# A change to a kernel

A Trainium2 kernel in raw Bass. Each change is traced through the code before it is run; then its result is given, and at the end why.

## The inputs

From the reference program:

~~~python
kernel_name = 'mk_xattn_ffn_d4_seqx_r8_470f25'
~~~

The reference program's inputs, by name, type and shape:

~~~text
x: float32 [4, 512, 128]
ctx_1024: float32 [4, 77, 128]
mask_Bx1xSxS2_ik0: int32 [4, 1, 512, 77]
mask_Bx1xS2_bk0: bool [4, 1, 77]
mask_BxSxS2_ik1: int32 [4, 512, 77]
L0_xattn_Wq: float32 [16, 128, 8]
L0_xattn_Wk: float32 [16, 128, 8]
L0_xattn_Wv: float32 [16, 128, 8]
L0_xattn_out_w: float32 [128, 128]
L0_xattn_out_b: float32 [128]
L0_xattn_coupling: float32 [16]
L0_ffn_fast_b: float32 [16, 16]
L0_ffn_w_fc: float32 [512, 128]
L0_ffn_w_proj: float32 [128, 512]
L0_ffn_u: float32 [512, 16]
L0_ffn_v: float32 [16, 128]
L0_ffn_gate: float32 []
L1_xattn_Wq: float32 [1024, 128]
L1_xattn_Wk: float32 [1024, 128]
L1_xattn_Wv: float32 [1024, 128]
L1_xattn_Wo: float32 [128, 1024]
L1_xattn_bo: float32 [128]
L1_ffn_We: float32 [8, 128, 128]
L1_ffn_be: float32 [8, 128]
L1_ffn_Wg: float32 [128, 8]
L1_ffn_bg: float32 [8]
L2_xattn_Wq: float32 [128, 128]
L2_xattn_Wk: float32 [128, 128]
L2_xattn_Wv: float32 [128, 128]
L2_xattn_Wp: float32 [128, 128]
L2_xattn_bp: float32 [128]
L2_ffn_ln_g: float32 [128]
L2_ffn_ln_b: float32 [128]
L2_ffn_attn_w: float32 [128, 128]
L2_ffn_attn_b: float32 [128]
L2_ffn_gate_w: float32 [128, 8]
L2_ffn_w1: float32 [8, 128, 512]
L2_ffn_b1: float32 [8, 512]
L2_ffn_w2: float32 [8, 512, 128]
L2_ffn_b2: float32 [8, 128]
L2_ffn_next_w: float32 [128, 128]
L2_ffn_next_b: float32 [128]
L3_xattn_wq: float32 [128, 128]
L3_xattn_wk: float32 [128, 128]
L3_xattn_wv: float32 [128, 128]
L3_xattn_w_out: float32 [128, 128]
L3_ffn_attn_nw: float32 [128]
L3_ffn_attn_nb: float32 [128]
L3_ffn_wg: float32 [128, 8]
L3_ffn_inter_w: float32 [8, 128, 512]
L3_ffn_inter_b: float32 [8, 512]
L3_ffn_output_w: float32 [8, 512, 128]
L3_ffn_output_b: float32 [8, 128]
L3_ffn_res_inter_w: float32 [128, 512]
L3_ffn_res_inter_b: float32 [512]
L3_ffn_res_output_w: float32 [512, 128]
L3_ffn_res_output_b: float32 [128]
L3_ffn_res_coef: float32 [128, 2]
~~~

## The kernel

This version passes the check below. Parts that the changes do not touch are left out, as marked.

~~~python
import math
from contextlib import ExitStack
import numpy as np
import concourse.bass as bass
from concourse import mybir
F32 = mybir.dt.float32
BF16 = mybir.dt.bfloat16
I32 = mybir.dt.int32
U32 = mybir.dt.uint32
U8 = mybir.dt.uint8
ALU = mybir.AluOpType
ACT = mybir.ActivationFunctionType
AX = mybir.AxisListType
P = 128
NB = 4
NT = 4
NTOK = NB * NT * P
CK = 77
NE = 8
FF = 512
NC = FF // P
# ... lines 22 to 38 left out
        self.sem = ctx.enter_context(nc.semaphore(name))
# ... lines 40 to 42 left out
    def plan(self, phase, per, reps=1):
        self.base[phase] = (self.total, per)
        self.total += per * reps
    def after(self, phase, j=0, b=0):
        base, per = self.base[phase]
        return b * per + (base + j + 1)
# ... lines 49 to 51 left out
        self.full = Event(nc, ctx, name + "_full")
        self.drained = Event(nc, ctx, name + "_drained", credit=1)
    def plan(self, phase, per, reps=1):
        self.full.plan(phase, per, reps)
        self.drained.plan(phase, per, reps)
    def wait_empty(self, pe, phase, j=0, b=0):
        pe.wait_ge(self.drained.sem, self.drained.after(phase, j - 1, b))
    def wait_full(self, eng, phase, j=0, b=0):
        eng.wait_ge(self.full.sem, self.full.after(phase, j, b))
    def wait_drained(self, eng, phase, j=0, b=0):
        eng.wait_ge(self.drained.sem, self.drained.after(phase, j, b))
# ... lines 63 to 68 left out
def four_layers(nc, a, out):
    ctx = ExitStack()
    with ctx:
        def sb(name, shape, dt=F32):
            return ctx.enter_context(nc.sbuf_tensor(name, shape, dt))
        def event(name, credit=0):
            return Event(nc, ctx, name, credit)
        S = [Bank(nc, ctx, f"scores{i}") for i in range(3)]
        TB = [Bank(nc, ctx, f"probsT{i}") for i in range(2)]
        O = Bank(nc, ctx, "mixed")
        X = Bank(nc, ctx, "transposed")
        Y = Bank(nc, ctx, "result")
        BANKS = S + TB + [O, X, Y]
        x = sb("x", [P, NB * NT, P])
        xn = sb("xn", [P, NT, P])
        z = sb("z", [P, NT, P])
        xnT = sb("xnT", [P, NT * P])
        stats = sb("stats", [P, NT, 6])
        mv = sb("mv", [P, NT, 2])
        ve = sb("ve", [P, NT])
        rstd = sb("rstd", [P, NT])
        stats_z = sb("stats_z", [P, NT, 6])
        mv_z = sb("mv_z", [P, NT, 2])
        ve_z = sb("ve_z", [P, NT])
        rstd_z = sb("rstd_z", [P, NT])
        minus_half = sb("minus_half", [P, NT])
        eps5 = sb("eps5", [P, NT])
        eps12 = sb("eps12", [P, NT])
# ... lines 97 to 102 left out
        hT = sb("hT", [P, NC, 512])
        ident = sb("ident", [P, P])
# ... lines 105 to 114 left out
        GB = sb("GB", [P, NB, H16, CK])
# ... lines 116 to 165 left out
        wgc = sb("wgc", [P, NE + 2])
        cols3 = sb("cols3", [P, 2 + NC])
# ... lines 168 to 177 left out
        gbf = GB[:, :, :, :].rearrange("p b h k -> p (b h k)")
# ... lines 179 to 195 left out
        loaded = {}
        for n in ("x", "const", "w0", "ctx", "mask1", "mask3", "ffn0", "attn1", "ffn1", "attn2", "ffn2", "attn3", "small3", "ffn3"):
            loaded[n] = event("loaded_" + n)
# ... lines 199 to 206 left out
        passed = event("passed")
        pool_passed = event("pool_passed")
        mv_ready = event("mv_ready")
# ... lines 210 to 215 stand in the diff
        den_ready = event("den_ready")
        scaled_ready = event("scaled_ready")
        square_ready = [event(f"square_ready{c}") for c in range(NC)]
# ... lines 219 to 221 left out
        x_done = event("x_done")
# ... lines 223 to 230 left out
        base_added = event("base_added")
# ... lines 232 to 243 left out
        def load(eng, group, dst, src, **kw):
            loads[group] += 16
            eng.dma_start(dst, src, **kw).then_inc(loaded[group].sem, 16)
        ATT = {
# ... lines 248 to 253 left out
        def plan_norm(L):
            for e in (stats_ready, mv_ready, ve_ready, rstd_ready):
                e.plan(L, 2 if L in ("L2f", "L3f") else 1, NB)
            xn_ready.plan(L, 1, NB)
            if L in ("L2f", "L3f"):
                z_ready.plan(L, 1, NB)
        def plan_attention(L):
            c = ATT[L]
            plan_norm(L)
            if c["H"] == 2:
# ... lines 264 to 268 left out
                x_done.plan(L, 1, NB)
# ... lines 270 to 274 left out
            max_ready.plan(L, 3 if c["bias"] else 1, NB * NT)
            exp_ready.plan(L, NT, NB)
            den_ready.plan(L, 2 if c["fold"] else 1, NB * NT)
            if c["fold"]:
# ... lines 279 to 285 stand in the diff
            return None if i == 0 else LAYERS[i - 1]
        INNER = {"L2f", "L3f"}
        def ln_stats_dve(dve, L, b, j=0, stats=stats, mv=mv):
            if j == 0:
                p = prev_of(L, b)
                if p is None:
                    dve.wait_ge(loaded["x"].sem, 16)
                else:
                    dve.wait_ge(x_done.sem, x_done.after(p, 0, b))
            else:
                dve.wait_ge(xn_ready.sem, xn_ready.after(L, 0, b))
            for t in range(NT):
                last = dve.bn_stats(stats[:, t, :], x[:, b * NT + t, :] if j == 0 else xn[:, t, :])
            last.then_inc(stats_ready.sem, 1)
            dve.wait_ge(stats_ready.sem, stats_ready.after(L, j, b))
            dve.sem_inc(passed.sem, 1)
            for t in range(NT):
                last = dve.bn_aggr(mv[:, t, :], stats[:, t, :])
            last.then_inc(mv_ready.sem, 1)
        def ln_rstd_pool(pool, L, b, j=0, mv=mv, ve=ve, rstd=rstd):
            eps = eps12 if (L == "L3f" and j == 1) else eps5
            pool.wait_ge(mv_ready.sem, mv_ready.after(L, j, b))
            pool.tensor_tensor(ve[:, :], mv[:, :, 1], eps[:, :], ALU.add).then_inc(ve_ready.sem, 1)
            pool.wait_ge(ve_ready.sem, ve_ready.after(L, j, b))
            pool.tensor_tensor(rstd[:, :], ve[:, :], minus_half[:, :], ALU.pow).then_inc(rstd_ready.sem, 1)
        def ln_apply_dve(dve, L, b, j=0, mv=mv, rstd=rstd):
            dve.wait_ge(rstd_ready.sem, rstd_ready.after(L, j, b))
            if j == 0:
                wait_xn_free(dve, L, b)
            src = (lambda t: x[:, b * NT + t, :]) if j == 0 else (lambda t: xn[:, t, :])
            dst, ev = (xn, xn_ready) if j == 0 else (z, z_ready)
            for t in range(NT):
                last = dve.tensor_scalar(dst[:, t, :], src(t), mv[:, t, 0:1], rstd[:, t:t + 1],
                                         ALU.subtract, ALU.mult)
            last.then_inc(ev.sem, 1)
        def wait_xn_free(dve, L, b):
            xt = XT_UNIT[L]
            if isinstance(b, int) and b == 0:
# ... lines 324 to 330 left out
        def front_dve(dve, L, b):
            for j in range(2 if L in INNER else 1):
                ln_stats_dve(dve, L, b, j)
                ln_apply_dve(dve, L, b, j)
        def front_pool(pool, L, b):
            for j in range(2 if L in INNER else 1):
                ln_rstd_pool(pool, L, b, j)
        def early_norm(eng, name, L):
            i = LAYERS.index(L) + 1
            if i == len(LAYERS) or name not in ("dve", "pool"):
# ... lines 341 to 351 stand in the diff
            for t in range(NT):
                last = pe.transpose(X.t[:, t * P:(t + 1) * P], xn[:, t, :], ident[:, :])
            last.then_inc(X.full.sem, 1)
        def front_act(act, L, b, free=None):
            X.wait_full(act, L, XT_UNIT[L], b)
            if free is not None:
                free(act)
            act.activation(xnT[:, :], X.t[:, :], ACT.Copy).then_inc(X.drained.sem, 1)
        def scores_pe(pe, L, b, t, banks=(0, 1, 2)):
# ... lines 361 to 363 left out
            lhs = xnT[:, t * P:(t + 1) * P]
            for j in banks:
# ... lines 366 to 369 left out
                if c["mask"] is not None:
                    pe.matmul(o, identb[:, :], spread(c["mask"][:, b * NT + t, :], 1, h1 - h0),
                              start=True, stop=False)
                pe.matmul(o, lhs, c["G"][:, b, h0:h1, :], start=c["mask"] is None, stop=True)\
                    .then_inc(S[j].full.sem, 1)
        def shift_dve(dve, L, b, t):
# ... lines 376 to 385 left out
            if c["bias"]:
                dve.tensor_tensor(m, m, head_bias[:, :], ALU.add).then_inc(max_ready.sem, 1)
                dve.wait_ge(max_ready.sem, max_ready.after(L, k * t + 1, 0) + b * (k * NT))
                dve.tensor_tensor(m, m, head_bias[:, :], ALU.subtract).then_inc(max_ready.sem, 1)
                dve.wait_ge(max_ready.sem, max_ready.after(L, k * t + 2, 0) + b * (k * NT))
            for bk, h0, h1 in parts:
                dve.tensor_tensor(prob[:, t, h0 * CK:h1 * CK].rearrange("p (h k) -> p h k", k=CK),
                                  bk.t[:, 0:(h1 - h0) * CK].rearrange("p (h k) -> p h k", k=CK),
                                  spread(m[:, h0:h1], 2, CK), ALU.subtract).then_inc(bk.drained.sem, 1)
        def exp_act(act, L, b, t):
            c = ATT[L]
            S[2].wait_drained(act, L, t, b)
            act.activation(prob[:, t, :], prob[:, t, :], ACT.Exp, scale=c["scale"]).then_inc(exp_ready.sem, 1)
# ... lines 399 to 455 left out
        def probT_act(act, L, b, t, units=(0,)):
# ... lines 457 to 468 left out
        def mixed_dve(dve, L, b, t):
            c = ATT[L]
            if c["fold"]:
                bk, u = (O, Y)[t % 2], t // 2
                bk.wait_full(dve, L, u, b)
                ins = dve.tensor_tensor(x[:, b * NT + t, :], x[:, b * NT + t, :], bk.t[:, 0:P], ALU.add)
# ... lines 475 to 483 left out
                              spread(r, 2, dv), ALU.mult).then_inc(O.drained.sem, 1)
        def tail_transposes_pe(pe, L, b, done=NT - 1):
            O.wait_drained(pe, L, done, b)
# ... lines 487 to 495 stand in the diff
        def tail_project_pe(pe, L, b, unit=NT):
            c = ATT[L]
            O.wait_drained(pe, L, unit, b)
            for t in range(NT):
                last = pe.matmul(Y.t[:, t * P:(t + 1) * P], mixT[:, t * P:(t + 1) * P], c["wout"],
                                 start=c["row"] is None and t == 0, stop=t == NT - 1, skip_group_check=True)
            last.then_inc(Y.full.sem, 1)
        def tail_act(act, L, b, unit=NT):
            O.wait_full(act, L, unit, b)
            act.activation(mixT[:, :], O.t[:, :], ACT.Copy).then_inc(O.drained.sem, 1)
        def tail_dve(dve, L, b):
            if ATT[L]["fold"]:
                dve.wait_ge(Y.drained.sem, Y.drained.after(L, 1, b))
# ... lines 509 to 521 stand in the diff
                if front is not None:
                    front_pe(eng, L, front)
                if ahead is not None:
# ... lines 525 to 533 stand in the diff
                mix_pe(eng, L, b, t)
            elif name == "act":
                probT_act(eng, L, b, t, (0, 1))
                if front is not None:
# ... lines 538 to 543 stand in the diff
            elif name == "dve":
                if before is not None:
# ... lines 546 to 551 stand in the diff
                    if t < NT - 1:
                        normalise_dve(eng, L, b, t + 1)
                    elif ahead is not None:
                        normalise_dve(eng, L, b + 1, 0)
                if ahead is not None:
# ... lines 557 to 567 stand in the diff
                    elif ahead is not None:
                        normalise_pool(eng, L, b + 1, 0)
        def prepared_pe(pe, L):
            for bk in BANKS:
                if "prep" + L in bk.drained.base:
                    bk.wait_drained(pe, "prep" + L, bk.drained.base["prep" + L][1] - 1)
        def run_attention16(eng, name, L):
            fold = ATT[L]["fold"]
# ... lines 576 to 581 left out
            if fold and name in ("dve", "pool"):
                (normalise_dve if name == "dve" else normalise_pool)(eng, L, 0, 0)
            if L == "L1x" and name != "pool":
                {"pe": folded_values_pe, "act": folded_values_act, "dve": folded_values_dve}[name](eng)
            if L == "L3x" and name in ("pe", "act"):
                for part in range(5, PREP03_PARTS):
                    {"pe": prep03_pe, "act": prep03_act}[name](eng, L, part)
# ... lines 589 to 616 stand in the diff
            if i == 0:
                X.wait_drained(pe, L, 0, b)
            bk = S[i]
            bk.wait_empty(pe, L, 0, b)
            for u in range(2):
                t = 2 * i + u
                o = bk.t[:, u * 2 * CK:(u + 1) * 2 * CK]
                if t == 0:
                    pe.matmul(o, ident[:, :], spread(causal[:, :], 1, 2), start=True, stop=False)
                last = pe.matmul(o, xnT[:, t * P:(t + 1) * P], G2[:, b, :, :], start=t != 0, stop=True)
            last.then_inc(bk.full.sem, 1)
        def pair_shift_dve(dve, b, i):
# ... lines 629 to 634 left out
            dve.tensor_tensor(prob[:, i, 0:4 * CK].rearrange("p (q k) -> p q k", k=CK), v, spread(m, 2, CK),
                              ALU.subtract).then_inc(S[i].drained.sem, 1)
# ... lines 637 to 751 left out
        def prep03_pe(pe, L, part):
# ... lines 753 to 755 left out
            if part == 0:
                X.wait_empty(pe, ph_, 0)
                if first:
                    pe.wait_ge(made.sem, MADE)
                    pe.wait_ge(loaded["ctx"].sem, 16)
                    for b in range(NB):
                        last = pe.transpose(X.t[:, b * CK:(b + 1) * CK], ctx_tok[:, b, :], ident[0:CK, 0:CK])
                else:
                    pe.wait_ge(loaded["attn3"].sem, LOADS["attn3"])
# ... lines 765 to 767 left out
                if first:
                    pe.wait_ge(loaded["w0"].sem, LOADS["w0"])
                    O.wait_empty(pe, ph_, 0)
                    pe.transpose(O.t[:, 0:P], w0[:, 0, :], ident[:, :]).then_inc(O.full.sem, 1)
# ... lines 772 to 824 left out
        def prep03_dve(dve, L, part):
            ph_ = "prep" + L
            if 1 <= part <= NB:
# ... lines 828 to 832 left out
                if b == NB - 1:
                    dve.wait_ge(dve_prep.sem, dve_prep.after(ph_, NB - 1))
                    dve.sem_inc(Y.drained.sem, 1)
# ... lines 836 to 858 left out
        def prep1_pe(pe):
            L = "prepL1x"
            pe.wait_ge(loaded["attn1"].sem, LOADS["attn1"])
# ... lines 862 to 930 left out
        def prep1_dve(dve):
            L = "prepL1x"
            dve.wait_ge(loaded["mask1"].sem, LOADS["mask1"])
# ... lines 934 to 963 left out
        def prep2_pe(pe):
            L = "prepL2x"
            pe.wait_ge(loaded["attn2"].sem, LOADS["attn2"])
# ... lines 967 to 974 left out
            for h, (bk, src) in enumerate(((S[0], Y), (S[1], O))):
                src.wait_drained(pe, L)
# ... lines 977 to 1015 left out
        mean, scale, hi, lo = wsc[:, 0, 0:5], wsc[:, 0, 8:13], wsc[:, 1, 0:5], wsc[:, 1, 8:13]
        def ternary_scales_dve(dve):
            dve.wait_ge(loaded["ffn0"].sem, LOADS["ffn0"])
# ... lines 1019 to 1058 left out
        def prep_ffn0_pe(pe):
            L = "prepL0f"
            pe.wait_ge(loaded["ffn0"].sem, LOADS["ffn0"])
# ... lines 1062 to 1097 left out
        def proj_pe(pe, L, b, w, row, ready, halfway=None):
# ... lines 1099 to 1111 left out
        def x_rows(b):
            return x[:, b * NT:(b + 1) * NT, :] if isinstance(b, int) else x[:, bass.ds(b * NT, NT), :]
        def add_result_dve(dve, L, b):
# ... lines 1115 to 1118 left out
            dve.sem_inc(x_done.sem, 1)
        def run_ffn0(eng, name):
            L = "L0f"
            def squares(b, chunks):
                for c in chunks:
                    FC_BANKS[c].wait_drained(eng, L, 0, b)
                    eng.tensor_tensor(hT[:, c, :], hT[:, c, :], hT[:, c, :], ALU.mult).then_inc(square_ready[c].sem, 1)
            if name == "act":
                eng.wait_ge(zeroed.sem, 16)
            def relus(b):
                for c, bk in enumerate(FC_BANKS):
                    bk.wait_full(eng, L, 0, b)
                    eng.activation(hT[:, c, :], bk.t[:, :], ACT.Relu).then_inc(bk.drained.sem, 1)
# ... lines 1132 to 1168 left out
        WHOLE = NB * NT
# ... lines 1170 to 1172 left out
        for key, dims in (("xnT", (NB, 512)), ("weighted", (2, 4, P)), ("odd", (2, P)), ("sums", (NT, P)),
                          ("lg", (WHOLE, NE)), ("ex", (WHOLE, NE)), ("second", (WHOLE, NE)), ("top", (WHOLE, 8)),
                          ("index", (WHOLE, 8)), ("indexf", (WHOLE, 8)), ("gates", (WHOLE, NE)), ("gs", (4, WHOLE))):
# ... lines 1176 to 1201 left out
        def run_ffn1(eng, name):
# ... lines 1203 to 1210 left out
            def keep_xnT_act(b):
                X.wait_full(eng, L, 0, b)
                eng.activation(f1["xnT"][:, bass.ds(b, 1), :].squeeze(1), X.t[:, :], ACT.Copy)
                eng.activation(xnT[:, :], X.t[:, :], ACT.Copy).then_inc(X.drained.sem, 1)
            def logits_dve(b):
                O.wait_full(eng, L, 0, b)
                d = f1["lg"][:, b * NT:(b + 1) * NT, :] if isinstance(b, int) else f1["lg"][:, bass.ds(b * NT, NT), :]
                eng.tensor_tensor(d, O.t[:, 0:NT * NE].rearrange("p (t e) -> p t e", t=NT),
                                  spread(bg1[:, :], 1, NT), ALU.add).then_inc(O.drained.sem, 1)
            def gates_dve():
# ... lines 1221 to 1226 left out
                lg_, ex_, second, top, index, indexf, gs_ = (f1[i] for i in (
# ... lines 1228 to 1269 left out
            def stage_act(b, half):
                src = f1["xnT"][:, b, :] if isinstance(b, int) else f1["xnT"][:, bass.ds(b, 1), :].squeeze(1)
                c = slice(256 * half, 256 * half + 256)
                eng.activation(mixT[:, c], src[:, c], ACT.Copy).then_inc(lhs_ready.sem, 1)
            def weigh_act(b, t):
# ... lines 1275 to 1277 left out
                for e in range(4):
                    last = eng.activation(f1["weighted"][:, t % 2, e, :], bk.t[:, e * P:(e + 1) * P], ACT.Copy,
                                          scale=gsel[:, t, 4 + e:5 + e])
                last.then_inc(bk.drained.sem, 1)
            def sum_pool(b, t):
# ... lines 1283 to 1288 left out
                if t == 0:
                    eng.wait_ge(x_done.sem, x_done.after(L, 0, b - 1))
# ... lines 1291 to 1296 left out
            def weigh_dve(b, t):
# ... lines 1298 to 1303 left out
                eng.scalar_tensor_tensor(xt, part(0), g(0), xt, ALU.mult, ALU.add).then_inc(chain.sem, 1)
# ... lines 1305 to 1309 left out
                eng.scalar_tensor_tensor(odd, part(3), g(3), odd, ALU.mult, ALU.add).then_inc(bk.drained.sem, 1)
            def select_dve(b):
                src = gates1[:, b * NT:(b + 1) * NT, :] if isinstance(b, int) else gates1[:, bass.ds(b * NT, NT), :]
                eng.tensor_copy(gsel[:, :, :], src).then_inc(selected.sem, 1)
            def finish_dve(b):
                eng.wait_ge(pool_sum.sem, pool_sum.after(L, 3 * NT - 1, b))
                eng.tensor_tensor(x_rows(b), x_rows(b), f1["sums"], ALU.add).then_inc(base_added.sem, 1)
                eng.wait_ge(base_added.sem, base_added.after(L, 0, b))
# ... lines 1318 to 1375 left out
            else:
# ... lines 1377 to 1382 left out
                if name == "act":
# ... lines 1384 to 1387 left out
                    eng.activation(f1["ex"], f1["lg"], ACT.Exp).then_inc(gate_exp.sem, 1)
# ... lines 1389 to 1404 left out
        def run_ffn2(eng, name):
            L = "L2f"
            def front(b):
                if name == "pe":
                    front_pe(eng, L, b)
                    eng.wait_ge(z_ready.sem, z_ready.after(L, 0, b))
# ... lines 1411 to 1461 left out
            def last_linear(b):
# ... lines 1463 to 1472 left out
                elif name == "act":
                    Y.wait_full(eng, L, 0, b)
                    if b:
                        eng.wait_ge(x_done.sem, x_done.after(L, 0, b - 1))
                    eng.activation(gout[:, :], Y.t[:, :], ACT.Gelu).then_inc(Y.drained.sem, 1)
                elif name == "dve":
                    Y.wait_drained(eng, L, 0, b)
                    eng.tensor_tensor(x_rows(b), x_rows(b), gout[:, :].rearrange("p (t d) -> p t d", t=NT), ALU.add)\
                        .then_inc(x_done.sem, 1)
            if name == "pe":
                eng.wait_ge(loaded["ffn2"].sem, LOADS["ffn2"])
            if name == "act":
                eng.wait_ge(loaded["ffn2"].sem, LOADS["ffn2"])
            if name == "dve":
                eng.wait_ge(loaded["ffn2"].sem, LOADS["ffn2"])
            if name in ("pe", "act"):
                front(0)
            attn_linear(0)
            hidden(0, 0)
            if name in ("dve", "pool"):
                front(1)
            for b in range(NB):
                for t in range(NT - 1):
                    hidden(b, t + 1)
                    if t == 2 and b < NB - 1 and name in ("pe", "act"):
                        front(b + 1)
# ... lines 1499 to 1502 left out
                if name in ("dve", "pool") and b < NB - 2:
                    front(b + 2)
                elif b == NB - 2:
                    early_norm(eng, name, L)
                down(b, NT - 1)
                last_linear(b)
# ... lines 1509 to 1526 stand in the diff
            res_exp.plan(L, 1)
            TB[1].plan("place", 1)
            for bk in FC_BANKS + [Y]:
# ... lines 1530 to 1532 left out
                bk.plan("experts", NE // 2)
            O.plan("experts", NE // 2)
            Y.plan("experts", NE // 2)
            for bk in FC_BANKS + [Y]:
# ... lines 1537 to 1559 stand in the diff
            pool.wait_ge(z_ready.sem, z_ready.after(L, 0, b))
            pool.sem_inc(pool_passed.sem, 1)
            pool.tensor_tensor(dst, z[:, :, :], spread(nw_all, 1, NT), ALU.mult).then_inc(normed_ready.sem, 1)
            pool.wait_ge(normed_ready.sem, normed_ready.after(L, 0, b))
            pool.sem_inc(pool_passed.sem, 1)
# ... lines 1565 to 1615 stand in the diff
                            .then_inc(bk.full.sem, 1)
                    proj_pe(eng, ph, u, res_w2, 4, lambda pe, u_, c: FC_BANKS[c].wait_drained(pe, ph, 0, u_))
                elif name == "act":
                    for c, bk in enumerate(FC_BANKS):
                        bk.wait_full(eng, ph, 0, u)
                        eng.activation(hT[:, c, :], bk.t[:, :], ACT.Gelu_apprx_tanh, bias=cols3[:, 2 + c:3 + c])\
                            .then_inc(bk.drained.sem, 1)
                elif name == "dve":
                    Y.wait_full(eng, ph, 0, u)
                    for t in range(NT):
                        g = b * NT + t
                        xt = x[:, g, :]
                        ins = eng.scalar_tensor_tensor(xt, Y.t[:, t * P:(t + 1) * P],
                                                       coef0[:, g:g + 1] if isinstance(b, int)
                                                       else coef0[:, bass.ds(g, 1)], xt, ALU.mult, ALU.add)
# ... lines 1631 to 1644 left out
            elif name == "act":
                eng.wait_ge(res_step.sem, res_step.after(L, 3))
                eng.activation(f3["ex"], f3["lg"], ACT.Exp).then_inc(res_exp.sem, 1)
            elif name == "dve":
# ... lines 1649 to 1654 left out
                def step(ins):
                    nonlocal m
                    m += 1
# ... lines 1658 to 1664 stand in the diff
                for g in range(WHOLE):
                    last = eng.max(top[:, g, :], lg_[:, g, 0:NE])
                k(last)
                for g in range(WHOLE):
                    last = eng.max_index(index[:, g, :].bitcast(U32), top[:, g, :], lg_[:, g, 0:NE])
                k(last)
                k(eng.tensor_copy(expert_of, index[:, :, 0].bitcast(U32)))
                k(eng.tensor_tensor(chosen, spread(iota8[:, :], 1, WHOLE), spread(expert_of, 2, NE), ALU.is_equal))
# ... lines 1673 to 1676 left out
                step(eng.tensor_reduce(place, counted, AX.X, ALU.add))
                step(eng.tensor_scalar(kept, place, float(CAP), None, ALU.is_lt))
                step(eng.scalar_tensor_tensor(slot, expert_of, float(CAP), place, ALU.mult, ALU.add))
                step(eng.tensor_scalar(dropped, kept, -float(2 * NTOK), float(2 * NTOK), ALU.mult, ALU.add))
                step(eng.tensor_tensor(slot_put, slot, dropped, ALU.add))
                step(eng.tensor_tensor(slot_get, slot, kept, ALU.mult))
                eng.wait_ge(res_exp.sem, res_exp.after(L))
                k(eng.tensor_reduce(gs_[:, 0, :], ex_[:, :, 0:NE], AX.X, ALU.add))
# ... lines 1685 to 1703 left out
            if name != "pool":
                eng.wait_ge(loaded["ffn3"].sem, LOADS["ffn3"])
# ... lines 1706 to 1747 left out
            elif name == "dve":
                for e in range(NE):
                    bo = tile_out(e)
                    bo.wait_full(eng, "experts", e // 2)
                    eng.tensor_tensor(expert_out[:, 2 * e:2 * e + 2, :], bo.t[:, 0:256].rearrange("p (j d) -> p j d", j=2),
                                      spread(out_b_all[:, e, :], 1, 2), ALU.add).then_inc(bo.drained.sem, 1)
# ... lines 1754 to 1761 left out
            if name == "dve":
                Y.wait_drained(eng, "L3f late")
                for b in range(NB):
# ... lines 1765 to 1769 left out
                    last.then_inc(x_done.sem, 1)
        def route_constants_pool(pool):
            pool.wait_ge(x_done.sem, x_done.after("L2f", 0, NB - 1))
# ... lines 1773 to 1778 left out
        LOADS = {}
# ... lines 1780 to 1798 left out
        def start_pe(pe):
            for i in range(WAVES):
                if i == 0:
                    pe.wait_ge(loaded["const"].sem, LOADS["const"])
# ... lines 1803 to 1813 left out
        def start_dve(dve):
            dve.memset(ph[:, 0:1], 0.0).then_inc(phase_d.sem, 1)
            dve.memset(ones16[:, :], 1.0)
            dve.wait_ge(loaded["const"].sem, LOADS["const"])
# ... lines 1818 to 1862 left out
        def _(sp):
# ... lines 1864 to 1911 left out
            if len(LAYERS) > 7:
                sp.wait_ge(x_done.sem, x_done.after("L2f", 0, NB - 1))
# ... lines 1914 to 1927 left out
                sp.wait_ge(x_done.sem, x_done.after("L3x", 0, NB - 1))
# ... lines 1929 to 1939 left out
            for b in range(NB):
                sp.wait_ge(x_done.sem, x_done.after(LAYERS[-1], 0, b))
# ... lines 1942 to 1946 left out
            for n in loaded:
                if loads[n] and n != "const":
                    sp.wait_ge(loaded[n].sem, loads[n])
        @block.gpsimd
        def _(pool):
            for bk in BANKS:
                pool.sem_inc(bk.drained.sem, 1)
            pool.sem_inc(pool_sum.sem, pool_sum.credit)
            pool.sem_inc(normed_ready.sem, normed_ready.credit)
# ... lines 1956 to 1994 left out
            pool.memset(hT[:, :, :], 0.0).then_inc(zeros_made.sem, 1)
# ... lines 1996 to 2034 left out
        def _(dve):
            start_dve(dve)
            for L in LAYERS:
# ... lines 2038 to 2046 left out
                if L == "L3x":
                    dve.wait_ge(loaded["mask3"].sem, LOADS["mask3"])
                    dve.tensor_scalar(mask3[:, :, :], mask_raw[:, :, :], 1.0, MASKED, ALU.is_equal, ALU.mult)\
                        .then_inc(mask_made.sem, 1)
                if L == "L1f":
                    dve.wait_ge(loaded["ffn1"].sem, LOADS["ffn1"])
# ... lines 2053 to 2063 left out
        def _(pe):
            start_pe(pe)
            for L in LAYERS:
# ... lines 2067 to 2079 left out
                if L == "L1f":
                    pe.wait_ge(loaded["ffn1"].sem, LOADS["ffn1"])
# ... lines 2082 to 2135 left out
~~~

## The check

Each version is built for the chip and then run in the instruction-level simulator with its race detector on. The run must end, and the outputs must be finite and agree with the reference within bounds. A version can fail by a data race, a semaphore race, a deadlock, NaN or inf, wrong values, a read of memory that it has not written, or a refusal by the build. The simulator fills memory that was never written with NaN and refuses most reads of bytes that still belong to an earlier tile.

## Change 1, to the kernel above

~~~diff
--- before.py
+++ after.py
@@ -210,6 +210,11 @@
         ve_ready = event("ve_ready")
         rstd_ready = event("rstd_ready")
         xn_ready = event("xn_ready")
+        stats3_ready = event("stats3_ready")
+        mv3_ready = event("mv3_ready")
+        ve3_ready = event("ve3_ready")
+        rstd3_ready = event("rstd3_ready")
+        xn3_ready = event("xn3_ready")
         z_ready = event("z_ready")
         max_ready = event("max_ready")
         exp_ready = event("exp_ready")
@@ -279,7 +284,12 @@
                 scaled_ready.plan(L, NT, NB)
                 O.plan(L, 2, NB); Y.plan(L, 2, NB); X.plan(L, 1, NB)
             else:
-                O.plan(L, NT + 1, NB); Y.plan(L, 1, NB); X.plan(L, 1, NB)
+                O.plan(L, NT + 1, NB); X.plan(L, 1, NB)
+                if L == "L3x":
+                    Y.plan(L, 1)
+                    Y.plan("L3x with norm", 3, NB - 1)
+                else:
+                    Y.plan(L, 1, NB)
             x_done.plan(L, 1, NB)
         def prev_of(L, b):
             i = LAYERS.index(L)
@@ -341,11 +351,6 @@
                 return
             if LAYERS[i] != "L3f":
                 (front_dve if name == "dve" else front_pool)(eng, LAYERS[i], 0)
-            elif name == "dve":
-                ffn3_stats(eng, 0, 0)
-                ffn3_base(eng, 0)
-            else:
-                ffn3_rstd(eng, 0, 0)
         def front_pe(pe, L, b):
             pe.wait_ge(xn_ready.sem, xn_ready.after(L, 0, b))
             X.wait_empty(pe, L, XT_UNIT[L], b)
@@ -487,9 +492,13 @@
             for t in range(NT):
                 last = pe.transpose(O.t[:, t * P:(t + 1) * P], mix[:, t, :], ident[:, :])
             last.then_inc(O.full.sem, 1)
+        def projection_unit(L, b):
+            if L != "L3x":
+                return L, 0, b
+            return ("L3x", 0, 0) if isinstance(b, int) and b == 0 else ("L3x with norm", 2, b - 1)
         def tail_bias_pe(pe, L, b):
             c = ATT[L]
-            Y.wait_empty(pe, L, 0, b)
+            Y.wait_empty(pe, *projection_unit(L, b))
             if c["row"] is not None:
                 pe.matmul(Y.t[:, :], ones[0:1, :], spread(rows[0:1, c["row"], :], 1, NT), start=True, stop=False,
                           skip_group_check=True)
@@ -509,13 +518,14 @@
                 dve.wait_ge(O.drained.sem, O.drained.after(L, 1, b))
                 dve.sem_inc(x_done.sem, 1)
                 return
-            Y.wait_full(dve, L, 0, b)
+            Y.wait_full(dve, *projection_unit(L, b))
             xb = x[:, bass.ds(b * NT, NT), :] if not isinstance(b, int) else x[:, b * NT:(b + 1) * NT, :]
             dve.tensor_tensor(xb, xb, Y.t[:, :].rearrange("p (t d) -> p t d", t=NT), ALU.add)\
                 .then_inc(Y.drained.sem, 1)
-            dve.wait_ge(Y.drained.sem, Y.drained.after(L, 0, b))
+            Y.wait_drained(dve, *projection_unit(L, b))
             dve.sem_inc(x_done.sem, 1)
-        def attention_step(eng, name, L, b, t, before=None, ahead=None, front=None, stats=None, tail=None):
+        def attention_step(eng, name, L, b, t, before=None, ahead=None, front=None, stats=None, tail=None,
+                           ffn=None):
             fold = ATT[L]["fold"]
             if name == "pe":
                 transposes_pe(eng, L, b, t, (0, 1))
@@ -525,9 +535,13 @@
                     scores_pe(eng, L, *ahead, (0,))
                 if tail is not None:
                     tail_transposes_pe(eng, L, tail)
+                if ffn is not None and t == 0:
+                    ffn3_transposes_pe(eng, ffn)
                 if ahead is not None:
                     scores_pe(eng, L, *ahead, (1, 2))
                 transposes_pe(eng, L, b, t, (2,))
+                if ffn is not None and t == 0:
+                    ffn3_logits_pe(eng, ffn)
                 if tail is not None:
                     tail_bias_pe(eng, L, tail)
                     tail_project_pe(eng, L, tail)
@@ -538,6 +552,8 @@
                     front_act(eng, L, front)
                 if tail is not None:
                     tail_act(eng, L, tail)
+                if ffn is not None and t == 0:
+                    ffn3_keep_act(eng, ffn)
                 probT_act(eng, L, b, t, (2,))
                 if ahead is not None:
                     exp_act(eng, L, *ahead)
@@ -546,6 +562,10 @@
                     mixed_dve(eng, L, *before)
                     if fold and before[1] == NT - 1:
                         tail_dve(eng, L, before[0])
+                if ffn is not None and t == 3:
+                    ffn3_base(eng, ffn)
+                if ffn is not None and t == 0:
+                    ffn3_z(eng, ffn)
                 if stats is not None:
                     ln_stats_dve(eng, L, stats)
                 if fold:
@@ -557,11 +577,21 @@
                     shift_dve(eng, L, *ahead)
                 if stats is not None:
                     ln_apply_dve(eng, L, stats)
+                if ffn is not None and t == 0:
+                    ffn3_logits_dve(eng, ffn)
                 if tail is not None and not fold:
                     tail_dve(eng, L, tail)
+                if ffn is not None and t == 2:
+                    ffn3_stats(eng, ffn, 0)
+                if ffn is not None and t == 3:
+                    ffn3_stats(eng, ffn, 1)
             elif name == "pool":
                 if stats is not None:
                     ln_rstd_pool(eng, L, stats)
+                if ffn is not None and t in (2, 3):
+                    ffn3_rstd(eng, ffn, t - 2)
+                if ffn is not None and t == 0:
+                    ffn3_normed(eng, ffn)
                 if fold:
                     if t < NT - 1:
                         normalise_pool(eng, L, b, t + 1)
@@ -589,28 +619,49 @@
             if L != "L0x" and name == "pe":
                 prepared_pe(eng, L)
             attention_step(eng, name, L, 0, 0, ahead=(0, 2))
-            with eng.Fori(0, NB - 1) as b:
-                attention_step(eng, name, L, b, 1, before=(b, 0), ahead=(b, 3), stats=b + 1)
-                attention_step(eng, name, L, b, 2, before=(b, 1), ahead=(b + 1, 0), front=b + 1)
-                attention_step(eng, name, L, b, 3, before=(b, 2), ahead=(b + 1, 1))
+            def batch(b, ffn=None):
+                attention_step(eng, name, L, b, 1, before=(b, 0), ahead=(b, 3), stats=b + 1, ffn=ffn)
+                attention_step(eng, name, L, b, 2, before=(b, 1), ahead=(b + 1, 0), front=b + 1, ffn=ffn)
+                attention_step(eng, name, L, b, 3, before=(b, 2), ahead=(b + 1, 1), ffn=ffn)
                 attention_step(eng, name, L, b + 1, 0, before=(b, 3), ahead=(b + 1, 2),
-                               tail=None if fold else b)
+                               tail=None if fold else b, ffn=ffn)
+            with_ffn = L == "L3x"
+            if with_ffn:
+                if name in ("pe", "act", "dve", "pool"):
+                    eng.wait_ge(loaded["small3"].sem, LOADS["small3"])
+                batch(0)
+                with eng.Fori(1, NB - 1) as b:
+                    batch(b, ffn=b - 1)
+            else:
+                with eng.Fori(0, NB - 1) as b:
+                    batch(b)
             b = NB - 1
-            attention_step(eng, name, L, b, 1, before=(b, 0), ahead=(b, 3))
-            attention_step(eng, name, L, b, 2, before=(b, 1))
+            ffn = b - 1 if with_ffn else None
+            attention_step(eng, name, L, b, 1, before=(b, 0), ahead=(b, 3), ffn=ffn)
+            attention_step(eng, name, L, b, 2, before=(b, 1), ffn=ffn)
             if name == "pool" and L == "L0x":
                 ternary_pool(eng)
             early_norm(eng, name, L)
-            attention_step(eng, name, L, b, 3, before=(b, 2))
+            attention_step(eng, name, L, b, 3, before=(b, 2), ffn=ffn)
             if name == "dve":
                 mixed_dve(eng, L, b, 3)
+                if with_ffn:
+                    ffn3_z(eng, ffn)
+                    ffn3_logits_dve(eng, ffn)
                 tail_dve(eng, L, b)
             elif not fold and name == "pe":
+                tail_transposes_pe(eng, L, b)
+                if with_ffn:
+                    ffn3_transposes_pe(eng, ffn)
+                    ffn3_logits_pe(eng, ffn)
                 tail_bias_pe(eng, L, b)
-                tail_transposes_pe(eng, L, b)
                 tail_project_pe(eng, L, b)
             elif not fold and name == "act":
                 tail_act(eng, L, b)
+                if with_ffn:
+                    ffn3_keep_act(eng, ffn)
+            elif with_ffn:
+                ffn3_normed(eng, ffn)
         PAIR_OUT = (O, S[2])
         def pair_scores_pe(pe, b, i):
             L = "L2x"
@@ -1509,18 +1560,29 @@
         RES_STEPS = 16
         f3 = {}
         at = NTOK * P // P
-        for key, dims in (("xnT", (NB, 512)), ("lg", (WHOLE, NE + 2)), ("ex", (WHOLE, NE + 2)), ("top", (WHOLE, 8)),
+        for key, dims in (("ex", (WHOLE, NE + 2)), ("top", (WHOLE, 8)),
                           ("index", (WHOLE, 8)), ("gs", (4, WHOLE))):
             size = int(np.prod(dims))
             f3[key] = flat[:, at:at + size].rearrange("p (a b) -> p a b", b=dims[1])
             at += size
         assert at <= NT * ROWS16
+        f3["lg"] = gbf[:, 4096:4096 + WHOLE * (NE + 2)].rearrange("p (a b) -> p a b", b=NE + 2)
+        xn3 = hT[:, 0, :].rearrange("p (t d) -> p t d", t=NT)
+        xnT3 = hT[:, 1, :]
+        def kept_xnT(b):
+            if isinstance(b, int):
+                return xnT[:, :] if b == NB - 1 else gbf[:, 2048 + 512 * b:2560 + 512 * b]
+            return gbf[:, 2048:4096].rearrange("p (b n) -> p b n", b=NB)[:, bass.ds(b, 1), :].squeeze(1)
+        def norm_unit(b, j):
+            return ("L3f norm", j, 0) if isinstance(b, int) and b == NB - 1 else ("L3x with norm", j, b)
         EARLY = NB - 1
         def plan_ffn3():
             L = "L3f"
-            plan_norm(L)
-            X.plan(L, 1, NB)
-            O.plan(L, 1, NB)
+            for e in (stats3_ready, mv3_ready, ve3_ready, rstd3_ready):
+                e.plan(L, 2, NB)
+            xn3_ready.plan(L, 1, NB)
+            z_ready.plan(L, 1, NB)
+            Y.plan("L3f norm", 2)
             base_added.plan(L, 1, NB)
             normed_ready.plan(L, 2, NB)
             res_step.plan(L, RES_STEPS)
@@ -1537,23 +1599,75 @@
                 bk.plan("L3f late", 1)
             x_done.plan(L, 1, NB)
         def ffn3_stats(dve, b, j):
-            ln_stats_dve(dve, "L3f", b, j, *((stats, mv) if j == 0 else (stats_z, mv_z)))
+            L = "L3f"
+            if j == 0:
+                dve.wait_ge(x_done.sem, x_done.after("L3x", 0, b))
+                if not (isinstance(b, int) and b == 0):
+                    dve.wait_ge(z_ready.sem, z_ready.after(L, 0, b - 1))
+            else:
+                dve.wait_ge(xn3_ready.sem, xn3_ready.after(L, 0, b))
+            for t in range(NT):
+                last = dve.bn_stats(stats_z[:, t, :], x[:, b * NT + t, :] if j == 0 else xn3[:, t, :])
+            last.then_inc(stats3_ready.sem, 1)
+            dve.wait_ge(stats3_ready.sem, stats3_ready.after(L, j, b))
+            dve.sem_inc(passed.sem, 1)
+            for t in range(NT):
+                last = dve.bn_aggr(mv_z[:, t, :], stats_z[:, t, :])
+            last.then_inc(mv3_ready.sem, 1)
         def ffn3_rstd(pool, b, j):
-            ln_rstd_pool(pool, "L3f", b, j, *((mv, ve, rstd) if j == 0 else (mv_z, ve_z, rstd_z)))
+            L = "L3f"
+            pool.wait_ge(mv3_ready.sem, mv3_ready.after(L, j, b))
+            pool.tensor_tensor(ve_z[:, :], mv_z[:, :, 1], (eps5, eps12)[j][:, :], ALU.add).then_inc(ve3_ready.sem, 1)
+            pool.wait_ge(ve3_ready.sem, ve3_ready.after(L, j, b))
+            pool.tensor_tensor(rstd_z[:, :], ve_z[:, :], minus_half[:, :], ALU.pow).then_inc(rstd3_ready.sem, 1)
         def ffn3_base(dve, b):
             L = "L3f"
+            dve.wait_ge(rstd3_ready.sem, rstd3_ready.after(L, 0, b))
             if not (isinstance(b, int) and b == 0):
                 dve.wait_ge(z_ready.sem, z_ready.after(L, 0, b - 1))
                 dve.wait_ge(base_added.sem, base_added.after(L, 0, b - 1))
-            ln_apply_dve(dve, L, b, 0)
-            dve.wait_ge(xn_ready.sem, xn_ready.after(L, 0, b))
-            dve.tensor_tensor(x_rows(b), x_rows(b), xn[:, :, :], ALU.add).then_inc(base_added.sem, 1)
+            for t in range(NT):
+                last = dve.tensor_scalar(xn3[:, t, :], x[:, b * NT + t, :], mv_z[:, t, 0:1], rstd_z[:, t:t + 1],
+                                         ALU.subtract, ALU.mult)
+            last.then_inc(xn3_ready.sem, 1)
+            dve.wait_ge(xn3_ready.sem, xn3_ready.after(L, 0, b))
+            dve.tensor_tensor(x_rows(b), x_rows(b), xn3, ALU.add).then_inc(base_added.sem, 1)
         def ffn3_z(dve, b):
             L = "L3f"
+            dve.wait_ge(rstd3_ready.sem, rstd3_ready.after(L, 1, b))
             if not (isinstance(b, int) and b == 0):
-                X.wait_full(dve, L, 0, b - 1)
+                Y.wait_full(dve, *norm_unit(b - 1, 0))
                 dve.wait_ge(normed_ready.sem, normed_ready.after(L, 0, b - 1))
-            ln_apply_dve(dve, L, b, 1, mv_z, rstd_z)
+            for t in range(NT):
+                last = dve.tensor_scalar(z[:, t, :], xn3[:, t, :], mv_z[:, t, 0:1], rstd_z[:, t:t + 1],
+                                         ALU.subtract, ALU.mult)
+            last.then_inc(z_ready.sem, 1)
+        def ffn3_transposes_pe(pe, b):
+            pe.wait_ge(z_ready.sem, z_ready.after("L3f", 0, b))
+            Y.wait_empty(pe, *norm_unit(b, 0))
+            for t in range(NT):
+                last = pe.transpose(Y.t[:, t * P:(t + 1) * P], z[:, t, :], ident[:, :])
+            last.then_inc(Y.full.sem, 1)
+        def ffn3_keep_act(act, b):
+            Y.wait_full(act, *norm_unit(b, 0))
+            if isinstance(b, int) and b == NB - 1:
+                act.activation(xnT[:, :], Y.t[:, :], ACT.Identity, scale=cols3[:, 0:1], bias=cols3[:, 1:2])\
+                    .then_inc(Y.drained.sem, 1)
+                return
+            act.activation(kept_xnT(b), Y.t[:, :], ACT.Identity, scale=cols3[:, 0:1], bias=cols3[:, 1:2])
+            act.activation(xnT3, Y.t[:, :], ACT.Identity, scale=cols3[:, 0:1], bias=cols3[:, 1:2])\
+                .then_inc(Y.drained.sem, 1)
+        def ffn3_logits_pe(pe, b):
+            src = xnT if isinstance(b, int) and b == NB - 1 else xnT3
+            Y.wait_empty(pe, *norm_unit(b, 1))
+            for t in range(NT):
+                last = pe.matmul(Y.t[:, t * 10:(t + 1) * 10], src[:, t * P:(t + 1) * P], wgc[:, :],
+                                 start=True, stop=True)
+            last.then_inc(Y.full.sem, 1)
+        def ffn3_logits_dve(dve, b):
+            Y.wait_full(dve, *norm_unit(b, 1))
+            d = f3["lg"][:, b * NT:(b + 1) * NT, :] if isinstance(b, int) else f3["lg"][:, bass.ds(b * NT, NT), :]
+            dve.tensor_copy(d, Y.t[:, 0:NT * 10].rearrange("p (t e) -> p t e", t=NT)).then_inc(Y.drained.sem, 1)
         def ffn3_normed(pool, b):
             L = "L3f"
             dst = normed[:, b * NT:(b + 1) * NT, :] if isinstance(b, int) else normed[:, bass.ds(b * NT, NT), :]
@@ -1565,51 +1679,25 @@
             pool.tensor_tensor(dst, dst, spread(nb_all, 1, NT), ALU.add).then_inc(normed_ready.sem, 1)
         def run_ffn3(eng, name):
             L = "L3f"
-            eng.wait_ge(loaded["small3"].sem, LOADS["small3"])
-            def logits_dve(b):
-                O.wait_full(eng, L, 0, b)
-                d = f3["lg"][:, b * NT:(b + 1) * NT, :] if isinstance(b, int) else f3["lg"][:, bass.ds(b * NT, NT), :]
-                eng.tensor_copy(d, O.t[:, 0:NT * 10].rearrange("p (t e) -> p t e", t=NT)).then_inc(O.drained.sem, 1)
+            last = NB - 1
             if name == "pe":
-                with eng.Fori(0, NB) as b:
-                    eng.wait_ge(z_ready.sem, z_ready.after(L, 0, b))
-                    X.wait_empty(eng, L, 0, b)
-                    for t in range(NT):
-                        last = eng.transpose(X.t[:, t * P:(t + 1) * P], z[:, t, :], ident[:, :])
-                    last.then_inc(X.full.sem, 1)
-                    X.wait_drained(eng, L, 0, b)
-                    O.wait_empty(eng, L, 0, b)
-                    for t in range(NT):
-                        last = eng.matmul(O.t[:, t * 10:(t + 1) * 10], xnT[:, t * P:(t + 1) * P], wgc[:, :],
-                                          start=True, stop=True)
-                    last.then_inc(O.full.sem, 1)
+                ffn3_transposes_pe(eng, last)
+                ffn3_logits_pe(eng, last)
             elif name == "act":
-                with eng.Fori(0, NB) as b:
-                    X.wait_full(eng, L, 0, b)
-                    eng.activation(f3["xnT"][:, bass.ds(b, 1), :].squeeze(1), X.t[:, :], ACT.Identity,
-                                   scale=cols3[:, 0:1], bias=cols3[:, 1:2])
-                    eng.activation(xnT[:, :], X.t[:, :], ACT.Identity, scale=cols3[:, 0:1], bias=cols3[:, 1:2])\
-                        .then_inc(X.drained.sem, 1)
+                ffn3_keep_act(eng, last)
             elif name == "dve":
-                with eng.Fori(0, NB - 1) as b:
-                    ffn3_stats(eng, b, 1)
-                    ffn3_stats(eng, b + 1, 0)
-                    ffn3_z(eng, b)
-                    ffn3_base(eng, b + 1)
-                    logits_dve(b)
-                ffn3_stats(eng, NB - 1, 1)
-                ffn3_z(eng, NB - 1)
-                logits_dve(NB - 1)
+                ffn3_stats(eng, last, 0)
+                ffn3_base(eng, last)
+                ffn3_stats(eng, last, 1)
+                ffn3_z(eng, last)
+                ffn3_logits_dve(eng, last)
             else:
-                with eng.Fori(0, NB - 1) as b:
-                    ffn3_rstd(eng, b, 1)
-                    ffn3_rstd(eng, b + 1, 0)
-                    ffn3_normed(eng, b)
-                ffn3_rstd(eng, NB - 1, 1)
-                ffn3_normed(eng, NB - 1)
+                ffn3_rstd(eng, last, 0)
+                ffn3_rstd(eng, last, 1)
+                ffn3_normed(eng, last)
             def mlp(b, ph, u):
                 if name == "pe":
-                    src = f3["xnT"][:, b, :] if isinstance(b, int) else f3["xnT"][:, bass.ds(b, 1), :].squeeze(1)
+                    src = kept_xnT(b)
                     for c, bk in enumerate(FC_BANKS):
                         bk.wait_empty(eng, ph, 0, u)
                         eng.matmul(bk.t[:, :], res_w1[:, c * P:(c + 1) * P], src, start=True, stop=True)\
@@ -1658,7 +1746,7 @@
                     ins.then_inc(route_step.sem, 1)
                     eng.wait_ge(route_step.sem, m)
                 lg_, ex_, top, index, gs_ = (f3[i] for i in ("lg", "ex", "top", "index", "gs"))
-                O.wait_drained(eng, L, 0, NB - 1)
+                Y.wait_drained(eng, *norm_unit(NB - 1, 1))
                 for i, (c0, c1) in enumerate(((0, NE), (NE, NE + 2))):
                     k(eng.tensor_reduce(gs_[:, i, :], lg_[:, :, c0:c1], AX.X, ALU.max))
                     k(eng.tensor_tensor(lg_[:, :, c0:c1], lg_[:, :, c0:c1], spread(gs_[:, i, :], 2, c1 - c0), ALU.subtract))
~~~

### Trace

1. Hunks in order.
   - Five new events: stats3, mv3, ve3, rstd3, xn3.
   - Bank Y in L3x becomes one unit "L3x" plus three repeats of three units "L3x with norm".
   - `early_norm` loses its L3f arm.
   - `projection_unit` names the Y unit of the projection in `tail_bias_pe` and `tail_dve`.
   - `attention_step` gains `ffn` on PE, ACT, DVE and Pool.
   - `run_attention16` gets `batch`, with batch 0 peeled for L3x, a small3 wait, and a reordered PE tail.
   - `f3["lg"]` and the kept xnT move to `gbf`; xn3 and xnT3 lie in hT chunks 0 and 1.
   - L3f no longer plans X and O; Y gets "L3f norm", 2 units.
   - The ffn3 helpers are rewritten, and `run_ffn3` keeps only batch 3 of the norm.
   - `mlp` reads `kept_xnT`; routing waits on Y.

2. Y unit counts. Let B be the base of "L3x". Projection 0 is unit B. `batch(1)` has ffn=0: transposes are repeat 0 j=0 (B+1), logits j=1 (B+2), and projection 1 is `("L3x with norm", 2, b - 1)` = repeat 0 j=2 (B+3). `batch(2)` gives B+4 to B+6. The tail has ffn=2 and projection 3 with `b - 1` = 2, giving B+7 to B+9. That is 1+3·3=10 units as planned. Batch 3 of the norm takes the two "L3f norm" units. PE issues transposes, logits, projection in that order, and the drainers are ACT, DVE, DVE. The counts agree.

3. Does an int/register mix pick a wrong unit? `batch(0)` passes int 0, so the tail takes ("L3x",0,0). Fori passes a register from 1, so `isinstance` is false and the repeat is b-1 = 0, 1. The last call passes int 3. `norm_unit(2,·)` with int 2 still gives "L3x with norm", repeat 2. Closed.

4. First dynamic trip, ffn value 0 in a register: `z_ready.after(L,0,b-1)` is base; `Y.full` for repeat -1 is base+1-3; `normed_ready` is base+1-2. Each is at or below counts already reached, so none can block, and no earlier z of this layer needs protecting.

5. Deadlock over step t=0 of `batch(1)`? DVE: `mixed_dve(1,3)`, whose mix was issued at the end of the previous PE step; then `ffn3_z` waits rstd3 j=1. Pool made that in t=3 from mv3, which DVE incremented at the end of t=3. PE: transposes (0,1), scores 0, `tail_transposes_pe` after `mixed_dve`, then `ffn3_transposes_pe` after z. ACT: probT (0,1), `tail_act`, `ffn3_keep_act`, probT 2. PE reaches transposes 2 before logits, and logits needs only `keep_act`, which precedes probT 2 on ACT. DVE passes `shift_dve` because scores (1,2) precede logits on PE, then drains logits, which releases `tail_bias_pe`. `tail_dve` follows. No cycle appears.

6. Steps t=2 and t=3: DVE ends t=2 with `ffn3_stats(…,0)`; Pool does rstd j=0 in t=2; DVE runs `ffn3_base` in t=3 right after `mixed_dve`, ends with stats j=1; Pool does rstd j=1. x_done for ffn=b-1 was incremented in the previous batch's t=0. Closed.

7. Last batch. After step 3, PE runs tail transposes, norm transposes, logits, bias, project; ACT runs `tail_act`, `keep_act`; DVE runs mixed, z, logits, tail; Pool falls to `elif with_ffn` and runs `ffn3_normed(2)`. The swapped bias/transposes order is needed because bias waits for the logits drain; here the transposes come first, so DVE's z is already possible. Then `run_ffn3` does batch 3 after `x_done.after("L3x",0,3)`. Closed.

8. Shared small buffers: mv_z, stats_z, ve_z and rstd_z now serve both j. Overwriting mv_z with j=1 follows a wait for xn3_ready, so the apply has read it and Pool has read it (rstd3 was made from it). Overwriting with the next j=0 follows `z_ready(b-1)`. rstd_z j=1 is written after mv3 j=1, which comes after xn3. ve_z j=1 likewise follows rstd3 j=0. The attention norm keeps stats, mv, ve and rstd to itself, so interleaving L3x's own norm is harmless.

9. xn3: the next write waits `z_ready(b-1)` and `base_added(b-1)`. The RAW from apply to add waits xn3_ready. The x rows of batch b-1 are touched only after x_done. z: overwritten after `Y.full` of the last transposes and Pool's first normed_ready, its only two readers. xnT3: ACT rewrites it after PE's next transposes are full, and the tensor page of the Trainium skill says matmuls complete in program order, so the previous logits are done.

10. xnT for batch 3: ACT writes it after "L3f norm" unit 0 is full, which is behind every L3x score matmul on PE. Logits read it after the drain. The late mlp also reads it. The early mlps read gbf, written by ACT before the xnT3 write whose increment PE waited for. Whether the expert section rewrites xnT before the late mlp lies in omitted lines; no printed line does.

11. hT reuse: mlp's ACT writes hT chunk 0 after its Y waits for batch 3, which follow z's read of xn3. L2f's last hT readers precede L3x on PE. Closed.

12. gbf sizes: 4·16·77 = 4928 columns if H16 is 16. Kept xnT uses 2048..3584, lg 4096..4256. In range. Does L3x read GB as its G? The ATT table is omitted. Were it GB, batch 2's G at 2464..3696 would be hit by kept batch 0 at 2048..2560. Printed lines do not show that; prep03 is shared by L0x and L3x, which points to a table other than L1x's. The place of `normed`, now written during L3x, is also omitted. Left open as the main risk.

13. small3 wait: all four engines wait on it inside L3x. The SP has an omitted group after the L2f x_done wait and another after the L3x wait. Were small3 in the second, this would deadlock; the name order attn3, small3, ffn3 fits the first. Not decidable from printed lines.

14. Legality: Pool operands ve_z, mv_z, rstd_z, z, normed are SBUF. PSUM Y is read by ACT and DVE only. Matmul outputs stay in one bank. Each logits matmul is its own start/stop group, so clearing of bits by the next start costs nothing. The new f3 total only shrinks.

15. Removed waits: X and O of L3f go together with their plans; routing now uses `Y.wait_drained(norm_unit(NB-1,1))`, which orders all lg copies on DVE.

16. Weighing: every printed protocol closes. The riskiest new access is ACT's write of kept xnT into gbf while L3x attention runs; its counts close, while its aliasing rests on unseen lines. Next is xnT held until the late mlp, where no printed line overwrites it. The forecast is a pass with that reserve.

Verdict before the run: it passes the check (chance of passing: 71 in 100).

### Result

The version passed the check.

## Why change 1 passed

A near version deadlocked:

~~~text
DeadlockException: Deadlock detected!
simulate(): machine quiescent with 8 timeline(s) still parked — deadlock:
  Core 0: PE waits for ACT, ACT waits for PE.
  The program has branches, so an instruction said to be still to come may never run.
  Core 0: PE is stuck at I-7054 (RegisterAlu, just before kernel.py:509): result_drained (Sem115) is 48 and must be >= 49. ACT I-1626 (Activation, kernel.py:1659) adds 1 on each pass of its loop, and ACT is stuck in that loop at I-1536; 13 more instructions would add to it.
[cut]
~~~

From that version to this one:

~~~diff
--- before.py
+++ after.py
@@ -578,4 +578,6 @@
                 if stats is not None:
                     ln_apply_dve(eng, L, stats)
+                if ffn is not None and t == 0:
+                    ffn3_logits_dve(eng, ffn)
                 if tail is not None and not fold:
                     tail_dve(eng, L, tail)
@@ -584,6 +586,4 @@
                 if ffn is not None and t == 3:
                     ffn3_stats(eng, ffn, 1)
-                if ffn is not None and t == 0:
-                    ffn3_logits_dve(eng, ffn)
             elif name == "pool":
                 if stats is not None:
@@ -648,7 +648,6 @@
                 if with_ffn:
                     ffn3_z(eng, ffn)
+                    ffn3_logits_dve(eng, ffn)
                 tail_dve(eng, L, b)
-                if with_ffn:
-                    ffn3_logits_dve(eng, ffn)
             elif not fold and name == "pe":
                 tail_transposes_pe(eng, L, b)
~~~

The easiest break is bank Y. In the closing t=0 step of `batch(b, ffn=b - 1)`, and again after step t=3 of the last batch, three units pass through it on PE: norm transposes, logits, then the projection of `tail`. `Y.wait_empty(pe, *projection_unit(L, b))` holds the projection until the logits are drained, and only `ffn3_logits_dve` does that. DVE therefore has to drain the logits before `tail_dve`, which begins with `Y.wait_full(dve, *projection_unit(L, b))`. The passing version places `ffn3_logits_dve(eng, ffn)` ahead of `tail_dve` in both the step and the last batch.

The near version had the two reversed: DVE waited for a projection that PE could not start, while PE waited for DVE's drain. Its message has PE stuck with `result_drained` at 48 and needing 49, one drain short, which is likely the logits drain. The message points to ACT as a unit that adds to this semaphore, but ACT likely drains only the norm transposes and then waits for later PE work. DVE does not appear in the printed part, so the PE and DVE pair comes from the code. The deciding rule, that a bank's units drain in the order in which PE fills them, comes from `wait_empty` and the issue order in the code.

On a chip. No chip run of this version is shown, and a pass in the simulator leaves that open.

The trace in hindsight. The forecast was right. Step 5 decided it, with "drains logits, which releases `tail_bias_pe`. `tail_dve` follows", exactly the order that the near version reversed. Step 7 is false in "the transposes come first, so DVE's z is already possible": `ffn3_z` waits for `rstd3_ready`, `Y.full` and `normed_ready`, none of them from the tail transposes. Those must come early because ACT runs `tail_act` before `ffn3_keep_act`, which the logits need. Recounts hold: 1+3·3=10 Y units, lg at 4096 to 4256, 4928 columns if H16 is 16. Steps 10, 12 and 13 rested partly on left-out lines. The pass settles, for the simulator, the doubts over the small3 load, over `gbf` aliasing, over the place of `normed` and over late use of `xnT`.

To carry over. When new fills are interleaved on a PSUM bank already shared by several engines, list the bank's units in PE order and check that each draining engine reaches its drain before any wait for a later unit of that bank, in the loop and in the peeled last batch alike.
